# A change to a kernel

A Trainium2 kernel in raw Bass. Each change is traced through the code before it is run; then its result is given, and at the end why.

## The inputs

From the reference program:

~~~python
kernel_name = 'mk_xattn_ffn_d1_seqx_r8_a23d23'
~~~

The reference program's inputs, by name, type and shape:

~~~text
x: float32 [32, 64, 128]
ctx_1024: float32 [32, 64, 128]
fside_BxSx3_0: float32 [32, 64, 3]
L0_xattn_Wq: float32 [128, 128]
L0_xattn_bq: float32 [128]
L0_xattn_Wk: float32 [128, 128]
L0_xattn_bk: float32 [128]
L0_xattn_Wv: float32 [128, 128]
L0_xattn_bv: float32 [128]
L0_xattn_Wo: float32 [128, 128]
L0_xattn_bo: float32 [128]
L0_xattn_dist_emb: float32 [33, 16]
L0_ffn_gate_wi: float32 [128, 512]
L0_ffn_gate_bi: float32 [512]
L0_ffn_gate_wo: float32 [512, 128]
L0_ffn_gate_bo: float32 [128]
L0_ffn_exp_wi: float32 [8, 128, 512]
L0_ffn_exp_bi: float32 [8, 512]
L0_ffn_exp_wo: float32 [8, 512, 128]
L0_ffn_exp_bo: float32 [8, 128]
~~~

## The kernel

This version passes the check below. Parts that the changes do not touch are left out, as marked.

~~~python
from contextlib import ExitStack
import numpy as np
import concourse.bass as bass
from concourse import mybir
F32 = mybir.dt.float32
BF16 = mybir.dt.bfloat16
I32 = mybir.dt.int32
U32 = mybir.dt.uint32
ALU = mybir.AluOpType
ACT = mybir.ActivationFunctionType
AX = mybir.AxisListType
P = 128
SELU_ALPHA = 1.6732632423543772
SELU_SCALE = 1.0507009873554805
EPS = 1e-5
TWO_ONES = float(np.array([0x3F803F80], np.uint32).view(np.float32)[0])
MAX_DIST = 5.0
CAND = 32
CAP = 128
PRODUCTS = [(0, 0), (0, 1), (0, 2), (1, 0), (1, 1), (2, 0)]
def build(nc, x, ctx_in, pos, Wq, bq, Wk, bk, Wv, bv, Wo, bo, emb, g_wi, g_bi, g_wo, g_bo, e_wi, e_bi, e_wo, e_bo, out):
    B, L, D = x.shape
    BINS1, H = emb.shape
    NB = BINS1 - 1
    HD = D // H
    T = B * L // P
    F = g_wi.shape[1]
    FC = F // P
    E = e_wi.shape[0]
    NG = 4
    TG = T // NG
    GTOK = TG * P
    BG = GTOK // L
    JB = P // NB
    IB = L // JB
    HP = H // 2
    NPR = len(PRODUCTS)
    PR_ROWS = 2 * NPR * HD
    BR = 2 * 3
    KR = PR_ROWS + BR
    VW = 2 * HD + 2
    SC = HD ** -0.5
    SLOTS = E * CAP
    NC = T * CAND // P
    XWW = 3 * D + 4 * E
    MAXRI = T * CAND // CAP
    assert (L, D, NB, HD, P // CAND, CAP) == (64, P, 32, 8, TG, P)
    st = ExitStack()
    with st:
        def dram(name, shape, dt):
            return nc.dram_tensor(name, shape, dt, kind="Internal").ap()
        def sb(name, shape, dt, where=st):
            return where.enter_context(nc.sbuf_tensor(name, shape, dt))
        def sem(name):
            return st.enter_context(nc.semaphore(name))
        part_dram = {s: dram(f"part_dram_{s}", [P, NPR, B * L], BF16) for s in "qk"}
        bins_dram = dram("bins_dram", [T, JB, IB, 2, L], BF16)
        X = sb("X", [P, T, D], F32)
# ... lines 59 to 78 left out
        XW = sb("XW", [P, T, XWW], BF16)
# ... lines 80 to 87 left out
        CX = sb("CX", [P, T, D], F32, ab)
        XN = sb("XN", [P, 2, TG, D], F32, ab)
        XCT = sb("XCT", [P, 4, GTOK], F32, ab)
        XT, CT = XCT[:, 0:2, :], XCT[:, 2:4, :]
# ... lines 92 to 95 left out
        KS = sb("KS", [KR, 2, HP, 2, GTOK], BF16, ab)
        QS = sb("QS", [KR, 2, HP, GTOK], BF16, ab)
        rest = sb("rest", [P, GTOK], F32, ab)
        parts = {s: sb(f"parts_{s}", [P, 2, 3, GTOK], BF16, ab) for s in "qk"}
        VD = sb("VD", [P, B, HP, VW], F32, ab)
        BB = sb("BB", [P, 4, IB * P], BF16, ab)
        OH = sb("OH", [P, 2, IB * P], BF16, ab)
# ... lines 103 to 107 left out
        BD = sb("BD", [P, 3, H, JB], BF16, ab)
# ... lines 109 to 111 left out
        PR = CX[:, :, :].rearrange("p (a t) (h k) -> p a (t h) k", a=2, k=L)
        PT = XCT[:, :, :].rearrange("p (a b) (c n) -> p a (b c) n", a=2, n=P)
        mx = sb("mx", [P, 2, H], F32, ab)
        rsum = sb("rsum", [P, H], F32, ab)
        AO = sb("AO", [P, 2, D], F32, ab)
        AOT = sb("AOT", [P, 2, P], F32, ab)
# ... lines 118 to 127 left out
        GT1 = sb("GT1", [P, T, P], BF16)
        XC = sb("XC", [P, NC, XWW], BF16)
        OC = sb("OC", [P, NC, D], F32)
        OCr = sb("OCr", [P, NC, D], F32)
        OC3 = sb("OC3", [P, 3, NC, D], BF16)
        G2 = sb("G2", [P, NC, SLOTS], BF16)
        XN2T = sb("XN2T", [P, T * P], F32)
        SG = sb("SG", [P, 2, FC, GTOK], F32)
        GE = sb("GE", [P, 2, GTOK], F32)
        GR = sb("GR", [P, 2, GTOK], F32)
        LG = sb("LG", [P, TG, D], F32)
# ... lines 139 to 146 left out
        Wr = sb("Wr", [P, T, E], F32)
        Ub = sb("Ub", [P, T], BF16)
        rank = sb("rank", [P, T], F32)
        cnt = sb("cnt", [P, E + 2], F32)
        cnt_i = sb("cnt_i", [P, 2], I32)
        slot = sb("slot", [P, NC, E], F32)
        GT2 = sb("GT2", [P, NC, E, P], BF16)
        XG = sb("XG", [P, SLOTS], F32)
        he = sb("he", [P, 2, FC, CAP], F32)
        hr = sb("hr", [P, 2, FC, CAP], F32)
        SE = sb("SE", [P, E, FC, CAP], F32)
        eb_exp = sb("eb_exp", [P, E, FC], F32)
        eb_lin = sb("eb_lin", [P, E, FC], F32)
        memc = sb("memc", [P, NC, E], BF16)
        wsl = sb("wsl", [P, E], F32)
        Yr = sb("Yr", [P, 2, 2, D], F32)
        Y3 = sb("Y3", [P, 3, E, D], BF16)
        pair = [st.enter_context(nc.psum_tensor(f"pair{i}", [P, 1024], F32)) for i in range(4)]
        bank = [pair[i // 2][:, 512 * (i % 2):512 * (i % 2) + 512] for i in range(8)]
        SPS = [bank[0], bank[1], bank[2], bank[3]]
        PTP = [bank[4], bank[5]]
        OPS, MPS = bank[6], bank[7]
        YB = [OPS, MPS, PTP[1], OPS]
        NY = len(YB)
        LGB = [PTP[0], PTP[1], MPS, SPS[0]]
        d_pos, bins_done, d_binw, oh_done, q_parts, k_parts, s_mm, pool_c = map(sem, (
            "d_pos", "bins_done", "d_binw", "oh_done", "q_parts", "k_parts", "s_mm", "pool_c"))
        pool_const, d_out, var_done, rstd_done, d_small, xn_done, xb_done = map(sem, (
            "pool_const", "d_out", "var_done", "rstd_done", "d_small", "xn_done", "xb_done"))
        var2_done, rstd2_done, d_watt, d_tab, ct_tr, k_mm, v_mm, ct_ev = map(sem, (
            "var2_done", "rstd2_done", "d_watt", "d_tab", "ct_tr", "k_mm", "v_mm", "ct_ev"))
        k_hi, v_ev, xt_tr, q_mm, xt_ev, q_hi, bcol_ready, df_done = map(sem, (
            "k_hi", "v_ev", "xt_tr", "q_mm", "xt_ev", "q_hi", "bcol_ready", "df_done"))
        f_done, sq_done, d2_clamped, sqrt_done, near_done, edge_done, ge_done, d_gate = map(sem, (
            "f_done", "sq_done", "d2_clamped", "sqrt_done", "near_done", "edge_done", "ge_done", "d_gate"))
        d_ew, ao_tr, wo_mm, aot_ev, sub_done, exp_done, pv_mm, p_tr = map(sem, (
            "d_ew", "ao_tr", "wo_mm", "aot_ev", "sub_done", "exp_done", "pv_mm", "p_tr"))
        pt_ev, n2_tr, n2_ev, consts2, h_mm, sg_done, cnt_done, xc_mm = map(sem, (
            "pt_ev", "n2_tr", "n2_ev", "consts2", "h_mm", "sg_done", "cnt_done", "xc_mm"))
        xc_ev, g1_tr, xg_mm, xg_ev, g2_tr, gt2_ev, eh_mm = map(sem, (
            "xc_ev", "g1_tr", "xg_mm", "xg_ev", "g2_tr", "gt2_ev", "eh_mm"))
        se_done, he_done, dve_c, bd_zero, wq_scaled, k_r, q_r, bd_ready = map(sem, (
            "se_done", "he_done", "dve_c", "bd_zero", "wq_scaled", "k_r", "q_r", "bd_ready"))
        x2_done, mv2_done, n2_done, ao_done, lg_mm, lg_ev, rank_mm, cnt_half = map(sem, (
            "x2_done", "mv2_done", "n2_done", "ao_done", "lg_mm", "lg_ev", "rank_mm", "cnt_half"))
        dve_outer, g1_done, slot_mm, dve_inner, g2_done, ws_mm = map(sem, (
            "dve_outer", "g1_done", "slot_mm", "dve_inner", "g2_done", "ws_mm"))
        wsl_done, hr_done, y_mm, yb_done, y3_done, sc_mm, oc3_done = map(sem, (
            "wsl_done", "hr_done", "y_mm", "yb_done", "y3_done", "sc_mm", "oc3_done"))
        shift_done, p0_done, p1_done, p2_done, x2r_done, eb_mm, eb_row = map(sem, (
            "shift_done", "p0_done", "p1_done", "p2_done", "x2r_done", "eb_mm", "eb_row"))
        mem_mm, mem_ev, y0_done, yr_done, gt1_ev, eo_scaled, g1_zero, vs_done, w3_done = map(sem, (
            "mem_mm", "mem_ev", "y0_done", "yr_done", "gt1_ev", "eo_scaled", "g1_zero", "vs_done", "w3_done"))
        gb_mm, gb_ready, back_mm, d_watt2, d_bo, base_ready, base_rows = map(sem, (
            "gb_mm", "gb_ready", "back_mm", "d_watt2", "d_bo", "base_ready", "base_rows"))
        rsum_done, stats_done, vd_zero = map(sem, ("rsum_done", "stats_done", "vd_zero"))
        d_cx = [sem(f"d_cx{g}") for g in range(NG)]
        d_x = [sem(f"d_x{g}") for g in range(NG)]
        x_back = [sem(f"x_back{q}") for q in range(NC)]
        d_bb = [sem(f"d_bb{i}") for i in range(4)]
        d_part = {s: [sem(f"d_{s}part{i}") for i in range(2)] for s in "qk"}
        d_stack = {s: [sem(f"d_{s}stack{i}") for i in range(2)] for s in "qk"}
        STORES = 3
        STACKS = {"k": 2, "q": 1}
        def chain(eng, s, first=0):
            n = [0]
            def link(ins):
                n[0] += 1
                ins.then_inc(s, 1)
                eng.wait_ge(s, first + n[0])
            return link, n
        xt_dram = x.rearrange("b l d -> (b l) d").rearrange("(t p) d -> p t d", p=P)
        cx_dram = ctx_in.rearrange("b l d -> (b l) d").rearrange("(t p) d -> p t d", p=P)
# ... lines 220 to 222 left out
        tiles = lambda g: slice(TG * g, TG * (g + 1))
        block = st.enter_context(nc.Block())
        @block.sync
        def _(sp):
# ... lines 227 to 231 left out
            for g in range(NG):
                sp.dma_start(X[:, tiles(g), :], xt_dram[:, tiles(g), :]).then_inc(d_x[g], 16)
            def store_bins():
                sp.wait_ge(bins_done, 1)
                for b2 in range(2):
                    sp.dma_start(bins_dram[:, :, :, b2, :].rearrange("t j i m -> (j i) t m"), binv[b2 * L:(b2 + 1) * L, :, :]).then_inc(d_binw, 16)
            def spread_bins(t):
                if t == 0:
                    sp.wait_ge(d_binw, 32)
                if t >= 4:
                    sp.wait_ge(oh_done, t - 3)
                sp.dma_start(BB[:, t % 4, :], bins_dram[t].rearrange("j i b m -> j (i b m)").unsqueeze(1).broadcast_to([JB, NB, IB * P])
                             ).then_inc(d_bb[t % 4], 16)
            def store_parts(s, g):
                sp.wait_ge({"q": q_parts, "k": k_parts}[s], g + 1)
                now = slice(GTOK * g, GTOK * (g + 1))
                dst, src = part_dram[s][:, :, now], parts[s][:, g % 2]
                for first, last in ((0, 3), (3, 5), (5, 6)):
                    if s == "k":
                        take = src[:, 0:last - first, :]
                    else:
                        i = PRODUCTS[first][0]
                        take = src[:, i:i + 1, :].broadcast_to([P, last - first, GTOK])
                    sp.dma_start(dst[:, first:last, :], take).then_inc(d_part[s][g % 2], 16)
# ... lines 256 to 282 left out
            for t in range(4, T):
# ... lines 284 to 290 left out
                if t == TG + 2:
                    sp.dma_start(w_gi[:, :], g_wi).then_inc(d_gate, 16)
                    sp.dma_start(w_go[:, :, :], g_wo.rearrange("(c p) h -> p c h", p=P)).then_inc(d_gate, 16)
                    sp.dma_start(gbi[:, :], g_bi.rearrange("(c p) -> p c", p=P), allow_slow_non_contiguous=True).then_inc(d_gate, 16)
                    sp.dma_start(gbo_b[:, :], row(g_bo).broadcast_to([P, D])).then_inc(d_gate, 16)
                if t >= T - E:
                    e = t - (T - E)
                    sp.dma_start(w_ei[:, e, :], e_wi[e]).then_inc(d_ew, 16)
                    sp.dma_start(w_eo[:, e, :, :], e_wo[e].rearrange("(c p) h -> p c h", p=P)).then_inc(d_ew, 16)
            sp.dma_start(ebi[:, :, :], e_bi.rearrange("e (c p) -> p e c", p=P), allow_slow_non_contiguous=True).then_inc(d_ew, 16)
            sp.dma_start(ebo_rows[1:2, :, :], e_bo.rearrange("(a e) h -> a e h", a=1)).then_inc(d_ew, 16)
            sp.wait_ge(cnt_done, 1)
            outer = sp.value_load(cnt_i[0:1, 0:1], min_val=1, max_val=P // CAND)
            for g in range(NG):
                sp.wait_ge(x_back[g], outer)
                sp.dma_start(out_dram[:, tiles(g), :], X[:, tiles(g), :]).then_inc(d_out, 16)
            sp.wait_ge(d_out, 16 * NG)
        @block.gpsimd
        def _(pool):
# ... lines 310 to 342 left out
            pool.wait_ge(xn_done, NG)
            nc.gpsimd.tensor_tensor(X[:, :, :], X[:, :, :], bo_b[:, :].unsqueeze(1).broadcast_to([P, T, D]), ALU.add).then_inc(xb_done, 1)
            pool.wait_ge(xb_done, 1)
            for g in range(NG):
                pool.wait_ge(var2_done, g + 1)
                nc.gpsimd.tensor_tensor(rstd[:, tiles(g)], vare[:, tiles(g)], half_neg[:, tiles(g)], ALU.pow).then_inc(rstd2_done, 1)
            pool.wait_ge(mv2_done, T)
            nc.gpsimd.memset(G1[:, :, :].rearrange("p t n -> p (t n)").bitcast(F32), 0.0).then_inc(g1_zero, 1)
# ... lines 351 to 360 left out
            link(nc.gpsimd.tensor_copy(w3[1], Wr[:, :, :]))
            nc.gpsimd.tensor_tensor(w3[2], Wr[:, :, :], w3[1], ALU.subtract).then_inc(w3_done, 1)
        @block.scalar
        def _(act):
# ... lines 365 to 367 left out
            for g in range(NG):
                act.dma_start(CX[:, tiles(g), :], cx_dram[:, tiles(g), :]).then_inc(d_cx[g], 16)
                if g == 0:
                    for i, w in ((1, Wk), (2, Wv)):
# ... lines 372 to 377 left out
            def base_values(a, c):
                nc.scalar.activation(QS[PR_ROWS:KR, a, c:c + 2, :], base_m[:, c:c + 2].unsqueeze(2).broadcast_to([BR, 2, GTOK]),
                                     ACT.Copy).then_inc(base_rows, 1)
            def evac_ct(g):
                act.wait_ge(ct_tr, g + 1)
                if g >= 2:
                    act.wait_ge(k_mm, g - 1)
                    act.wait_ge(v_mm, g - 1)
                nc.scalar.activation(CT[:, g % 2, :].rearrange("p (b i j) -> p b i j", b=BG, j=JB),
                                     PTP[g % 2][:, :].rearrange("p (b j i) -> p b i j", b=BG, j=JB), ACT.Copy).then_inc(ct_ev, 1)
            def k_first(g):
                act.wait_ge(k_mm, g + 1)
                if g >= 2:
                    act.wait_ge(d_part["k"][g % 2], 16 * STORES * (g // 2))
                nc.scalar.activation(parts["k"][:, g % 2, 0, :], bank[g][:, :], ACT.Identity, bias=bcols[:, 1:2]).then_inc(k_hi, 1)
            def values(g):
                act.wait_ge(v_mm, g + 1)
                for h2 in range(2):
                    q = slice(h2 * L, (h2 + 1) * L)
                    nc.scalar.activation(VD[q, BG * g:BG * (g + 1), :, h2 * HD:(h2 + 1) * HD],
                                         (OPS, MPS)[g % 2][q, :].rearrange("p (b c d) -> p b c d", b=BG, c=HP), ACT.Copy).then_inc(v_ev, 1)
            def layer_norm(src, dst, g, done):
                for t in range(TG * g, TG * g + TG):
                    last = nc.scalar.activation(dst(t), src[:, t, :], ACT.Identity, scale=rstd[:, t:t + 1], bias=shift[:, t:t + 1])
                last.then_inc(done, 1)
            def ln_group(g):
                act.wait_ge(d_x[g], 16)
                act.wait_ge(shift_done, 1)
                if g >= 2:
                    act.wait_ge(xt_tr, g - 1)
                layer_norm(X, lambda t: XN[:, g % 2, t % TG, :], g, xn_done)
            def norm2(g):
                act.wait_ge(shift_done, g + 2)
                layer_norm(X, lambda t: XN2[:, t, :], g, n2_done)
            def evac_xt(g):
                act.wait_ge(xt_tr, g + 1)
                if g >= 2:
                    act.wait_ge(q_mm, g - 1)
                nc.scalar.activation(XT[:, g % 2, :], PTP[g % 2][:, :], ACT.Copy).then_inc(xt_ev, 1)
            def q_first(g):
                act.wait_ge(q_mm, g + 1)
                if g >= 2:
                    act.wait_ge(d_part["q"][g % 2], 16 * STORES * (g // 2))
                nc.scalar.activation(parts["q"][:, g % 2, 0, :], bank[g][:, :], ACT.Identity, bias=bcols[:, 3:4]).then_inc(q_hi, 1)
            evac_ct(0)
            evac_ct(1)
# ... lines 424 to 456 left out
            def aot(t):
                act.wait_ge(ao_tr, t + 1)
                if t >= 2:
                    act.wait_ge(wo_mm, t - 1)
                nc.scalar.activation(AOT[:, t % 2, :], MPS[:, 0:P], ACT.Identity, bias=bcols[:, 2:3]).then_inc(aot_ev, 1)
            def first_part(g):
                act.wait_ge(n2_done, g + 1)
                nc.scalar.activation(XW[:, tiles(g), 0:D], XN2[:, tiles(g), :], ACT.Copy).then_inc(p0_done, 1)
            def second_part(g):
                act.wait_ge(x2r_done, g + 1)
                nc.scalar.activation(XW[:, tiles(g), D:2 * D], x2r[:, :, :], ACT.Copy).then_inc(p1_done, 1)
            def evac_n2(g):
                act.wait_ge(n2_tr, g + 1)
                if g == 0:
                    act.wait_ge(s_mm, T)
                nc.scalar.activation(XN2T[:, GTOK * g:GTOK * (g + 1)], PTP[g % 2][:, :], ACT.Copy).then_inc(n2_ev, 1)
            for t in range(T):
                act.wait_ge(sub_done, t + 1)
# ... lines 475 to 514 left out
            for i in range(2):
                act.wait_ge(eb_mm, i + 1)
                nc.scalar.activation(ebo_rows[0:1, 4 * i:4 * i + 4, :].rearrange("a e h -> a (e h)"), SPS[2 + i][0:1, :], ACT.Copy).then_inc(eb_row, 1)
            act.wait_ge(consts2, 2)
            act.wait_ge(cnt_done, 1)
            outer = act.value_load(cnt_i[0:1, 0:1], min_val=1, max_val=P // CAND)
            inner = act.value_load(cnt_i[0:1, 1:2], min_val=1, max_val=MAXRI)
            with act.Fori(0, outer) as ro:
                for q in range(NC):
                    act.wait_ge(xc_mm, ro * NC + q + 1)
                    nc.scalar.activation(XC[:, q, :], bank[q][:, 0:XWW], ACT.Copy).then_inc(xc_ev, 1)
                for half in range(2):
                    act.wait_ge(g1_tr, ro * 2 + half + 1)
                    nc.scalar.activation(GT1[:, half * (T // 2):(half + 1) * (T // 2), :].rearrange("p t n -> p (t n)"),
                                         PTP[half][:, :].bitcast(BF16), ACT.Copy).then_inc(gt1_ev, 1)
                with act.Fori(ro * inner, ro * inner + inner) as k:
                    for i in range(2):
                        act.wait_ge(xg_mm, k * 2 + i + 1)
                        nc.scalar.activation(XG[:, i * 512:(i + 1) * 512], (OPS, MPS)[i][:, :], ACT.Copy).then_inc(xg_ev, 1)
                    def weigh(i):
                        if i == 0:
                            act.wait_ge(wsl_done, k + 1)
                        act.wait_ge(y_mm, k * NY + i + 1)
                        for j in range(2):
                            e = 2 * i + j
                            last = nc.scalar.activation(Y3[:, 0, e, :], YB[i][:, j * D:(j + 1) * D], ACT.Identity, scale=wsl[:, e:e + 1])
                        last.then_inc(y0_done, 1)
# ... lines 542 to 555 left out
        def _(dve):
# ... lines 557 to 559 left out
            dve.wait_ge(d_pos, 48)
            nc.vector.tensor_tensor(df, posq[:, :, :].unsqueeze(2).broadcast_to([P, T, L, 3]), posk, ALU.subtract).then_inc(df_done, 1)
            for g in range(NG):
                dve.wait_ge(d_x[g], 16)
# ... lines 564 to 571 left out
            link(last)
            nc.vector.tensor_scalar(vare[:, :], mv[:, :, 1], EPS, None, ALU.add).then_inc(var_done, 1)
            dve.wait_ge(d_watt2, 32)
            nc.vector.tensor_scalar(w_q[:, :], w_att[:, 0, :], SC, None, ALU.mult).then_inc(wq_scaled, 1)
# ... lines 576 to 579 left out
            def split(s, g, first_step=False):
                hi, bias, done_r = ((k_hi, bcols[:, 1:2], k_r), (q_hi, bcols[:, 3:4], q_r))[s == "q"]
                dve.wait_ge(hi, g + 1)
                p3 = parts[s][:, g % 2]
                nc.vector.scalar_tensor_tensor(out=rest[:, :], in0=bank[g][:, :], scalar=bias, in1=p3[:, 0, :],
                                               op0=ALU.add, op1=ALU.subtract).then_inc(done_r, 1)
                if first_step:
                    return
                split_end(s, g)
            def split_end(s, g):
                done_r, done = ((k_r, k_parts), (q_r, q_parts))[s == "q"]
                p3 = parts[s][:, g % 2]
                dve.wait_ge(done_r, g + 1)
                link(nc.vector.tensor_copy(p3[:, 1, :], rest[:, :]))
                nc.vector.tensor_tensor(p3[:, 2, :], rest[:, :], p3[:, 1, :], ALU.subtract).then_inc(done, 1)
                dve.wait_ge(done, g + 1)
            def shifts(ts):
                return nc.vector.scalar_tensor_tensor(out=shift[:, ts], in0=mv[:, ts, 0], scalar=-1.0, in1=rstd[:, ts], op0=ALU.mult, op1=ALU.mult)
            dve.wait_ge(rstd_done, 1)
            shifts(slice(0, T)).then_inc(shift_done, 1)
            dve.wait_ge(shift_done, 1)
            split("k", 0)
            dve.wait_ge(sqrt_done, 1)
            link(nc.vector.tensor_scalar(dv, dv, NB / MAX_DIST, float(NB), ALU.mult, ALU.min))
            nc.vector.tensor_scalar(rt, dv, 2.0 ** 23, -2.0 ** 23, ALU.add, ALU.add).then_inc(near_done, 1)
            dve.wait_ge(d_tab, 48)
            link(nc.vector.tensor_tensor(tab[:, :], tab[:, :], tab_last[:, :], ALU.subtract))
# ... lines 607 to 615 left out
            link(nc.vector.tensor_tensor(dv, sm, d2, ALU.is_gt))
            nc.vector.tensor_tensor(binv[:, :, :], rt, dv, ALU.subtract).then_inc(bins_done, 1)
            split("q", 0)
            split("k", 1)
# ... lines 620 to 634 left out
            def one_hot(t):
                dve.wait_ge(d_bb[t % 4], 16 * (t // 4 + 1))
                if t >= 2:
                    dve.wait_ge(s_mm, t - 1)
                nc.vector.tensor_scalar(OH[:, t % 2, :], BB[:, t % 4, :], bin_id[:, 0:1], None, ALU.is_equal).then_inc(oh_done, 1)
            def shifts2(g):
                dve.wait_ge(rstd2_done, g + 1)
                shifts(tiles(g)).then_inc(shift_done, 1)
            def parts2(g):
                dve.wait_ge(p0_done, g + 1)
                nc.vector.tensor_tensor(x2r[:, :, :], XN2[:, tiles(g), :], XW[:, tiles(g), 0:D], ALU.subtract).then_inc(x2r_done, 1)
            def parts2_end(g):
                dve.wait_ge(x2r_done, g + 1)
                dve.wait_ge(p1_done, g + 1)
                nc.vector.tensor_tensor(XW[:, tiles(g), 2 * D:3 * D], x2r[:, :, :], XW[:, tiles(g), D:2 * D], ALU.subtract).then_inc(p2_done, 1)
                dve.wait_ge(p2_done, g + 1)
            def after_attention(r, t):
                if r is not None:
                    dve.wait_ge(wo_mm, r + 1)
                    nc.vector.tensor_tensor(X[:, r, :], X[:, r, :], MPS[:, P:2 * P], ALU.add).then_inc(x2_done, 1)
                if t is not None:
                    dve.wait_ge(pv_mm, t + 1)
# ... lines 657 to 669 left out
                if r is not None:
                    dve.wait_ge(stats_done, r + 1)
                    nc.vector.bn_aggr(mv[:, r, :], stats[:, r, :]).then_inc(mv2_done, 1)
                    if r % TG == TG - 1:
                        dve.wait_ge(mv2_done, r + 1)
                        g = r // TG
                        nc.vector.tensor_scalar(vare[:, tiles(g)], mv[:, tiles(g), 1], EPS, None, ALU.add).then_inc(var2_done, 1)
            dve.wait_ge(pool_const, 4)
            split("q", 1)
# ... lines 679 to 684 left out
            for t in range(T):
# ... lines 686 to 692 left out
                nc.vector.tensor_tensor(PR[:, t % 2].rearrange("p h (i k) -> p h i k", i=2), rows,
                                        mx[:, t % 2].unsqueeze(2).unsqueeze(3).broadcast_to([P, H, 2, L // 2]), ALU.subtract).then_inc(sub_done, 1)
                if t + 2 < T:
                    one_hot(t + 2)
# ... lines 697 to 706 left out
                if t == 9:
                    dve.wait_ge(d_gate, 64)
                    nc.vector.tensor_scalar(w_go[:, :, :], w_go[:, :, :], SELU_SCALE, None, ALU.mult)
                    nc.vector.tensor_scalar(gb_exp[:, :], gbi[:, :], float(np.log(SELU_ALPHA)), None, ALU.add).then_inc(consts2, 1)
            after_attention(None, T - 1)
            after_attention(T - 2, None)
            dve.wait_ge(pool_const, 5)
            def gate_logits(g, us, n, o):
                dve.wait_ge(lg_mm, n)
                nc.vector.tensor_tensor(LG[:, us, :], o[:, :].rearrange("p (t h) -> p t h", t=TG)[:, us, :],
                                        gbo_b[:, :].unsqueeze(1).broadcast_to([P, us.stop - us.start, D]), ALU.add).then_inc(lg_ev, 1)
                dve.wait_ge(lg_ev, n)
            def maxima(g, us):
                for u in range(us.start, us.stop):
                    last = nc.vector.max(v8[:, TG * g + u, :], LG[:, u, :])
                link(last)
            def places_of_maxima(g, us):
                for u in range(us.start, us.stop):
                    last = nc.vector.max_index(i8[:, TG * g + u, :], v8[:, TG * g + u, :], LG[:, u, :])
                return last
            every = slice(0, TG)
            def choose():
                ts = slice(0, T)
                e_ = lambda a: a[:, :].unsqueeze(1).broadcast_to([P, T, E])
                link(nc.vector.tensor_copy(i2f[:, ts, :], i8[:, ts, 0:2]))
                for k_ in range(2):
                    last = nc.vector.tensor_tensor(eq[:, k_, ts], i2f[:, ts, k_:k_ + 1].broadcast_to([P, T, E]), e_(exp_iota), ALU.is_equal)
                link(last)
                link(nc.vector.tensor_tensor(XW[:, ts, 3 * D + 3 * E:], eq[:, 0, ts], eq[:, 1, ts], ALU.add))
                nc.vector.reduce_max(Ub[:, ts], XW[:, ts, 3 * D + 3 * E:], AX.X).then_inc(f_done, 1)
                link(nc.vector.tensor_tensor(vs[:, ts], v8[:, ts, 0], v8[:, ts, 1], ALU.add))
                nc.vector.reciprocal(vs[:, ts], vs[:, ts]).then_inc(vs_done, 1)
            for g in range(NG):
                for c in range(FC):
# ... lines 741 to 744 left out
                    nc.vector.scalar_tensor_tensor(out=SG[:, g % 2, c, :], in0=GE[:, n % 2, :], scalar=SELU_ALPHA,
                                                   in1=GR[:, n % 2, :], op0=ALU.min, op1=ALU.add).then_inc(sg_done, 1)
                    if n == 1:
                        after_attention(T - 1, None)
# ... lines 749 to 754 left out
                if g == 0:
                    dve.wait_ge(gb_mm, 1)
                    nc.vector.tensor_tensor(gbo_b[:, :], gbo_b[:, :], OPS[:, 0:D], ALU.add).then_inc(gb_ready, 1)
                    dve.wait_ge(gb_ready, 1)
                    shifts2(NG - 1)
                    parts2(NG - 2)
                    dve.wait_ge(d_ew, 16 * (2 * E + 2))
                    nc.vector.tensor_scalar(eb_lin[:, :, :], ebi[:, :, :], -SELU_ALPHA, None, ALU.add)
                    nc.vector.tensor_scalar(eb_exp[:, :, :], ebi[:, :, :], float(np.log(SELU_ALPHA)), None, ALU.add).then_inc(consts2, 1)
                    dve.wait_ge(consts2, 2)
                if g >= 1:
# ... lines 766 to 772 left out
                one = slice(u, u + 1)
                gate_logits(NG - 1, one, NG + u, LGB[u])
                maxima(NG - 1, one)
                last = places_of_maxima(NG - 1, one)
            link(last)
            choose()
            ts = slice(0, T)
            FAR = 4.0 * B * L
            link(nc.vector.tensor_scalar(rank[:, :], Ub[:, :], -FAR, FAR, ALU.mult, ALU.add))
            dve.wait_ge(rank_mm, 1)
            link(nc.vector.tensor_tensor(rank[:, :], rank[:, :], MPS[:, T * E:T * E + T], ALU.add))
            nc.vector.reduce_max(cnt[:, 0:1], MPS[:, T * E + T:T * E + 2 * T], AX.X)
            link(nc.vector.reduce_sum(cnt[:, 2:], MPS[:, 0:T * E].rearrange("p (t e) -> p e t", e=E), AX.X))
            link(nc.vector.reduce_max(cnt[:, 1:2], cnt[:, 2:], AX.X))
            nc.vector.tensor_scalar(cnt[:, 0:1], cnt[:, 0:1], float(CAND - 1), float(CAND), ALU.add, ALU.max)
            link(nc.vector.tensor_scalar(cnt[:, 1:2], cnt[:, 1:2], float(CAP - 1), float(CAP), ALU.add, ALU.max))
            link(nc.vector.tensor_scalar(cnt[:, 1:2], cnt[:, 1:2], float(MAXRI * CAP), None, ALU.min))
            link(nc.vector.tensor_copy(cnt_i[:, :], cnt[:, 0:2]))
            nc.vector.tensor_scalar(cnt_i[:, 0:1], cnt_i[:, 0:1], CAND.bit_length() - 1, None, ALU.logical_shift_right).then_inc(cnt_half, 1)
            nc.vector.tensor_scalar(cnt_i[:, 1:2], cnt_i[:, 1:2], CAP.bit_length() - 1, None, ALU.logical_shift_right).then_inc(cnt_done, 1)
            dve.wait_ge(cnt_half, 1)
            dve.wait_ge(cnt_done, 1)
            outer = dve.value_load(cnt_i[0:1, 0:1], min_val=1, max_val=P // CAND)
            inner = dve.value_load(cnt_i[0:1, 1:2], min_val=1, max_val=MAXRI)
            OSTEPS, ISTEPS = 10, 2
            dve.wait_ge(g1_zero, 1)
            with dve.Fori(0, outer) as ro:
                olink, on = chain(dve, dve_outer, ro * OSTEPS)
                for j in range(TG):
                    last = nc.vector.tensor_tensor(G1[:, j::TG, j * CAND:(j + 1) * CAND],
                                                   rank[:, j::TG].unsqueeze(2).broadcast_to([P, NC, CAND]),
                                                   slot_iota[:, 0:CAND].unsqueeze(1).broadcast_to([P, NC, CAND]), ALU.is_equal)
                last.then_inc(g1_done, 1)
                dve.wait_ge(g1_done, ro + 1)
                olink(nc.vector.tensor_scalar(rank[:, :], rank[:, :], -float(CAND), None, ALU.add))
                olink(nc.vector.memset(OC[:, :, :], 0.0))
                dve.wait_ge(mem_mm, ro + 1)
                nc.vector.tensor_copy(memc[:, :, :], OPS[:, 0:NC * E].rearrange("p (q e) -> p q e", e=E)).then_inc(mem_ev, 1)
                dve.wait_ge(mem_ev, ro + 1)
                olink(nc.vector.tensor_scalar(slot[:, :, :], memc[:, :, :], -FAR, FAR, ALU.mult, ALU.add))
                dve.wait_ge(slot_mm, ro + 1)
                olink(nc.vector.tensor_tensor(slot[:, :, :], slot[:, :, :], MPS[:, 0:NC * E].rearrange("p (q e) -> p q e", e=E), ALU.add))
                with dve.Fori(ro * inner, ro * inner + inner) as k:
                    ilink, inn = chain(dve, dve_inner, k * ISTEPS)
                    for q in range(NC):
                        last = nc.vector.tensor_tensor(G2[:, q, :].rearrange("p (e s) -> p e s", e=E),
                                                       slot[:, q, :].unsqueeze(2).broadcast_to([P, E, CAP]),
                                                       slot_iota[:, :].unsqueeze(1).broadcast_to([P, E, CAP]), ALU.is_equal)
                        last.then_inc(g2_done, 1)
                    dve.wait_ge(g2_done, k * NC + NC)
                    ilink(nc.vector.tensor_scalar(slot[:, :, :], slot[:, :, :], -float(CAP), None, ALU.add))
                    def evac_gt2(q):
                        dve.wait_ge(g2_tr, k * NC + q + 1)
                        nc.vector.tensor_copy(GT2[:, q].rearrange("p e n -> p (e n)"), PTP[q % 2][:, :].bitcast(BF16)).then_inc(gt2_ev, 1)
                    def selu(e):
                        dve.wait_ge(he_done, k * E + e + 1)
                        for c in range(FC // 2, FC):
                            last = nc.vector.tensor_scalar(hr[:, e % 2, c, :], bank[e % 4][:, c * CAP:(c + 1) * CAP],
                                                           eb_lin[:, e, c:c + 1], -SELU_ALPHA, ALU.add, ALU.max)
                        last.then_inc(hr_done, 1)
                        dve.wait_ge(hr_done, k * E + e + 1)
                        nc.vector.scalar_tensor_tensor(out=SE[:, e], in0=he[:, e % 2], scalar=SELU_ALPHA, in1=hr[:, e % 2],
                                                       op0=ALU.min, op1=ALU.add).then_inc(se_done, 1)
                    def weigh_rest(i):
                        dve.wait_ge(y0_done, k * NY + i + 1)
                        for j in range(2):
                            e = 2 * i + j
                            last = nc.vector.scalar_tensor_tensor(out=Yr[:, i % 2, j], in0=YB[i][:, j * D:(j + 1) * D], scalar=wsl[:, e:e + 1],
                                                                  in1=Y3[:, 0, e, :], op0=ALU.mult, op1=ALU.subtract)
                        last.then_inc(yr_done, 1)
                        dve.wait_ge(yr_done, k * NY + i + 1)
                        es = slice(2 * i, 2 * i + 2)
                        nc.vector.tensor_copy(Y3[:, 1, es], Yr[:, i % 2]).then_inc(yb_done, 1)
                        dve.wait_ge(yb_done, k * NY + i + 1)
                        nc.vector.tensor_tensor(Y3[:, 2, es], Yr[:, i % 2], Y3[:, 1, es], ALU.subtract).then_inc(y3_done, 1)
                    evac_gt2(0)
                    evac_gt2(1)
                    dve.wait_ge(ws_mm, k + 1)
                    nc.vector.reduce_sum(wsl[:, :], OPS[:, 0:3 * E].rearrange("p (e s) -> p e s", s=3), AX.X).then_inc(wsl_done, 1)
                    dve.wait_ge(wsl_done, k + 1)
                    evac_gt2(2)
                    selu(0)
                    evac_gt2(3)
                    for e in range(1, E):
                        selu(e)
                        if e % 2 == 1 and e >= 3:
                            weigh_rest((e - 3) // 2)
                    weigh_rest(NY - 1)
                    dve.wait_ge(sc_mm, k + 1)
                    ilink(nc.vector.tensor_tensor(OC[:, :, :], OC[:, :, :], bank[4][:, :].rearrange("p (q h) -> p q h", q=NC), ALU.add))
                    assert inn[0] == ISTEPS, inn
                for i in range(2):
                    qs = slice(2 * i, 2 * i + 2)
                    olink(nc.vector.tensor_copy(OC3[:, 0, qs], OC[:, qs, :]))
                    olink(nc.vector.tensor_tensor(OCr[:, qs, :], OC[:, qs, :], OC3[:, 0, qs], ALU.subtract))
                    olink(nc.vector.tensor_copy(OC3[:, 1, qs], OCr[:, qs, :]))
                    nc.vector.tensor_tensor(OC3[:, 2, qs], OCr[:, qs, :], OC3[:, 1, qs], ALU.subtract).then_inc(oc3_done, 1)
                for q in range(NC):
                    dve.wait_ge(back_mm, ro * NC + q + 1)
                    nc.vector.tensor_tensor(X[:, tiles(q), :], X[:, tiles(q), :], bank[q][:, :].rearrange("p (t h) -> p t h", t=TG), ALU.add).then_inc(x_back[q], 1)
                for q in range(NC):
                    dve.wait_ge(x_back[q], ro + 1)
                assert on[0] == OSTEPS, on
        @block.tensor
        def _(pe):
            mm, tr = nc.tensor.matmul, nc.tensor.transpose
            def ctx_transposes(g):
                pe.wait_ge(d_cx[g], 16)
                if g >= 2:
                    pe.wait_ge(ct_ev, g - 1)
                for u in range(TG):
                    last = tr(PTP[g % 2][:, u * P:(u + 1) * P], CX[:, TG * g + u, :], ident[:, :])
                last.then_inc(ct_tr, 1)
            def project_kv(g):
                pe.wait_ge(ct_ev, g + 1)
                mm(bank[g][:, :], w_att[:, 1, :], CT[:, g % 2, :], start=True, stop=True).then_inc(k_mm, 1)
                if g >= 2:
                    pe.wait_ge(v_ev, 2 * (g - 1))
                wv = w_att[:, 2, :].rearrange("p (c h d) -> p h c d", h=2, d=HD)
                for b in range(BG):
                    for h2 in range(2):
                        last = mm((OPS, MPS)[g % 2][h2 * L:(h2 + 1) * L, b * L:(b + 1) * L],
                                  CT[:, g % 2, b * L:(b + 1) * L], wv[:, h2], start=True, stop=True)
                last.then_inc(v_mm, 1)
# ... lines 897 to 904 left out
            def x_transposes(g):
                pe.wait_ge(xn_done, g + 1)
                if g >= 2:
                    pe.wait_ge(xt_ev, g - 1)
                else:
                    pe.wait_ge(ct_ev, NG)
                for u in range(TG):
                    last = tr(PTP[g % 2][:, u * P:(u + 1) * P], XN[:, g % 2, u, :], ident[:, :])
                last.then_inc(xt_tr, 1)
            def project_q(g):
                pe.wait_ge(xt_ev, g + 1)
                pe.wait_ge(k_r, g + 1)
                mm(bank[g][:, :], w_q[:, :], XT[:, g % 2, :], start=True, stop=True).then_inc(q_mm, 1)
            pe.wait_ge(wq_scaled, 1)
            for g in range(2):
# ... lines 920 to 951 left out
            def p_transposes(t):
                pe.wait_ge(exp_done, t + 1)
                for half in range(2):
                    if t >= 1:
                        pe.wait_ge(pt_ev, 2 * (t - 1) + half + 1)
                    else:
                        pe.wait_ge(xt_ev, NG)
                    for c in range(4):
                        cc = 4 * half + c
                        last = tr(PTP[half][:, c * P:(c + 1) * P], PR[:, t % 2, 2 * cc:2 * cc + 2, :].rearrange("p h k -> p (h k)"), ident[:, :])
                    last.then_inc(p_tr, 1)
            def p_v(t):
                if t >= 1:
                    pe.wait_ge(ao_done, t)
                else:
                    pe.wait_ge(v_ev, 2 * NG)
                for c in range(HP):
                    if c % 4 == 0:
                        pe.wait_ge(pt_ev, 2 * t + c // 4 + 1)
                    for b2 in range(2):
                        last = mm(OPS[b2 * L:(b2 + 1) * L, c * VW:(c + 1) * VW], PT[:, t % 2, c, b2 * L:(b2 + 1) * L],
                                  VD[:, 2 * t + b2, c, :], start=True, stop=True)
                last.then_inc(pv_mm, 1)
            def ao_transpose(t):
                pe.wait_ge(ao_done, t + 1)
                if t >= 1:
                    pe.wait_ge(x2_done, t)
                tr(MPS[:, 0:P], AO[:, t % 2, :], ident[:, :]).then_inc(ao_tr, 1)
            def out_project(t):
                pe.wait_ge(aot_ev, t + 1)
                mm(MPS[:, P:2 * P], AOT[:, t % 2, :], w_att[:, 3, :], start=True, stop=True).then_inc(wo_mm, 1)
            x_transposes(2)
            biases(0)
# ... lines 985 to 990 left out
            def n2_transposes(g):
                pe.wait_ge(n2_done, g + 1)
                if g >= 2:
                    pe.wait_ge(n2_ev, g - 1)
                else:
                    pe.wait_ge(pt_ev, 2 * (T - 1 + g) - 1 + g)
                for u in range(TG):
                    last = tr(PTP[g % 2][:, u * P:(u + 1) * P], XN2[:, TG * g + u, :], ident[:, :])
                last.then_inc(n2_tr, 1)
            def hidden(g, c):
                n = FC * g + c
                if n == 0:
                    pe.wait_ge(d_gate, 64)
                if n in (0, 2):
                    pe.wait_ge(sub_done, T - 1 + n // 2)
                if c == 0:
                    pe.wait_ge(n2_ev, g + 1)
                if n >= 4:
                    pe.wait_ge(sg_done, n - 3)
                mm(SPS[n % 4][:, :], w_gi[:, c * P:(c + 1) * P], XN2T[:, GTOK * g:GTOK * (g + 1)], start=True, stop=True).then_inc(h_mm, 1)
            for t in range(T):
                if t == T - 1:
# ... lines 1013 to 1028 left out
            def gate_correction():
                for c in range(FC):
                    last = mm(OPS[:, 0:D], neg_alpha[:, :], w_go[:, c, :], start=(c == 0), stop=(c == FC - 1))
                last.then_inc(gb_mm, 1)
            def expert_corrections():
                for i in range(2):
                    pe.wait_ge(eo_scaled, i + 1)
                    for c in range(FC // 2):
                        last = mm(SPS[2 + i][0:1, :], neg_alpha[:, 0:1], w_eo[:, 4 * i:4 * i + 4, c, :], start=(c == 0), stop=(c == FC // 2 - 1))
                    last.then_inc(eb_mm, 1)
# ... lines 1039 to 1070 left out
            mm(MPS[:, T * E:T * E + T], lower[:, :], Ub[:, :], start=True, stop=True)
            mm(MPS[:, T * E + T:T * E + 2 * T], ones_bf[:, :], Ub[:, :], start=True, stop=True).then_inc(rank_mm, 1)
            expert_corrections()
            pe.wait_ge(cnt_done, 1)
# ... lines 1075 to 1078 left out
            with pe.Fori(0, outer) as ro:
                pe.wait_ge(g1_done, ro + 1)
                for q in range(NC):
                    for j in range(TG):
                        last = mm(OPS[:, q * E:(q + 1) * E], G1[:, TG * q + j, :], XW[:, TG * q + j, 3 * D + 3 * E:], start=(j == 0), stop=(j == TG - 1))
                last.then_inc(mem_mm, 1)
                def places():
                    pe.wait_ge(mem_ev, ro + 1)
                    for q in range(NC - 1):
                        mm(MPS[:, (q + 1) * E:NC * E].rearrange("p (q e) -> p q e", e=E), ones_bf[:, :],
                           memc[:, q:q + 1, :].broadcast_to([P, NC - 1 - q, E]), start=(q == 0), stop=False, skip_group_check=True)
                    mm(MPS[:, 0:NC * E].rearrange("p (q e) -> p q e", e=E), lower[:, :], memc[:, :, :], start=False, stop=True,
                       skip_group_check=True).then_inc(slot_mm, 1)
                def g1_transposes(half):
                    pb = PTP[half][:, :].bitcast(BF16)
                    for u in range(T // 2):
                        last = tr(pb[:, u * P:(u + 1) * P], G1[:, half * (T // 2) + u, :], ident_bf[:, :])
                    last.then_inc(g1_tr, 1)
# ... lines 1097 to 1104 left out
                with pe.Fori(ro * inner, ro * inner + inner) as k:
                    for q in range(NC):
                        pe.wait_ge(g2_done, k * NC + q + 1)
                        pe.wait_ge(xc_ev, ro * NC + q + 1)
                        for s in range(3):
                            for i in range(2):
# ... lines 1111 to 1114 left out
                    def g2_transposes(q):
                        if q >= 2:
                            pe.wait_ge(gt2_ev, k * NC + q - 1)
                        pb = PTP[q % 2][:, :].bitcast(BF16)
                        for e in range(E):
                            last = tr(pb[:, e * P:(e + 1) * P], G2[:, q, e * CAP:(e + 1) * CAP], ident_bf[:, :])
                        last.then_inc(g2_tr, 1)
                    def hidden(e):
                        if e >= 4:
                            pe.wait_ge(se_done, k * E + e - 3)
                        b = bank[e % 4]
                        for c in range(FC):
                            last = mm(b[:, c * CAP:(c + 1) * CAP], w_ei[:, e, c * P:(c + 1) * P], XG[:, e * CAP:(e + 1) * CAP],
                                      start=True, stop=True)
                        last.then_inc(eh_mm, 1)
                    def output(e):
                        i, j = e // 2, e % 2
                        pe.wait_ge(se_done, k * E + e + 1)
                        if e == 0:
                            pe.wait_ge(wsl_done, k + 1)
                        if e == 4:
                            pe.wait_ge(gt2_ev, k * NC + NC)
                        if e == E - 2:
                            pe.wait_ge(yr_done, k * NY + 1)
                        o = YB[i][:, j * D:(j + 1) * D]
                        mm(o, ones_row[:, :], ebo_rows[:, e, :], start=True, stop=False)
                        for c in range(FC):
                            last = mm(o, SE[:, e, c, :], w_eo[:, e, c, :], start=False, stop=(c == FC - 1))
                        if j == 1:
                            last.then_inc(y_mm, 1)
                    def scatter(i):
                        pe.wait_ge(y3_done, k * NY + i + 1)
                        for q in range(NC):
                            for e in range(2 * i, 2 * i + 2):
                                for s in range(3):
                                    last = mm(PTP[0][:, q * D:(q + 1) * D], GT2[:, q, e, :], Y3[:, s, e, :],
                                              start=(i == 0 and q == 0 and e == 0 and s == 0), stop=(e == E - 1 and s == 2), skip_group_check=True)
                        return last
                    pe.wait_ge(gt1_ev, ro * 2 + 2)
                    g2_transposes(0)
                    g2_transposes(1)
                    pe.wait_ge(xg_ev, k * 2 + 2)
                    hidden(0)
                    for e in range(E):
                        for q in range(NC):
                            last = mm(OPS[:, 3 * e:3 * e + 3], G2[:, q, e * CAP:(e + 1) * CAP],
                                      XC[:, q, 3 * D + e:3 * D + 3 * E:E], start=(q == 0), stop=(q == NC - 1))
                    last.then_inc(ws_mm, 1)
                    g2_transposes(2)
                    hidden(1)
                    g2_transposes(3)
                    for e in range(2, E + 2):
                        if e < E:
                            hidden(e)
                        output(e - 2)
                        if e == E - 1:
                            scatter(0)
                    for i in range(1, NY):
                        last = scatter(i)
                    last.then_inc(sc_mm, 1)
                for q in range(NC):
                    if q % 2 == 0:
                        pe.wait_ge(oc3_done, ro * 2 + q // 2 + 1)
                    for j in range(TG):
                        for s in range(3):
                            last = mm(bank[q][:, j * D:(j + 1) * D], GT1[:, TG * q + j, :], OC3[:, s, q, :], start=(s == 0), stop=(s == 2))
                    last.then_inc(back_mm, 1)
_INS = ['x', 'ctx_1024', 'fside_BxSx3_0', 'L0_xattn_Wq', 'L0_xattn_bq', 'L0_xattn_Wk', 'L0_xattn_bk', 'L0_xattn_Wv',
        'L0_xattn_bv', 'L0_xattn_Wo', 'L0_xattn_bo', 'L0_xattn_dist_emb', 'L0_ffn_gate_wi', 'L0_ffn_gate_bi',
        'L0_ffn_gate_wo', 'L0_ffn_gate_bo', 'L0_ffn_exp_wi', 'L0_ffn_exp_bi', 'L0_ffn_exp_wo', 'L0_ffn_exp_bo']
def kernel(**inputs):
    import numpy as _np
    import concourse.bacc as _bacc
    from concourse import mybir as _mybir
    from concourse.bass_utils import run_bass_kernel_spmd as _run
    nc = _bacc.Bacc("TRN2", target_bir_lowering=False, num_devices=1)
    arrays, args = {}, []
    for name in _INS:
        a = _np.ascontiguousarray(inputs[name])
        arrays[f"in_{name}_dram"] = a
        args.append(nc.dram_tensor(f"in_{name}_dram", a.shape, _mybir.dt.from_np(a.dtype), kind="ExternalInput").ap())
    out = nc.dram_tensor("out_dram", inputs['x'].shape, _mybir.dt.float32, kind="ExternalOutput").ap()
    build(nc, *args, out)
    r = _run(nc, [arrays], core_ids=[0])
    return r.results[0]["out_dram"]
~~~

## The check

Each version is built for the chip and then run in the instruction-level simulator with its race detector on. The run must end, and the outputs must be finite and agree with the reference within bounds. A version can fail by a data race, a semaphore race, a deadlock, NaN or inf, wrong values, a read of memory that it has not written, or a refusal by the build. The simulator fills memory that was never written with NaN and refuses most reads of bytes that still belong to an earlier tile. The race detector takes semaphore waits and drains, with what follows from them, as order. Queue order serves between TensorE's matmuls and transposes, except in the row-tile case below; on another engine it does not order a compute instruction's write after an earlier compute instruction's read, whatever the distance. It also counts as data races, when nothing orders them, two engines on one PSUM bank and 32-partition quadrant, reads included; two matmuls from different row tiles of one tiling mode into one bank and quadrant; and two Pool instructions in which different Q7 cores both read or both write the same 16 partitions, the cores being counted from each operand's start partition. A wait on an engine's compute instruction covers its earlier compute instructions. Most reads of SBUF or PSUM bytes last written under another tensor's name are refused, padding included.

## Change 1, to the kernel above

~~~diff
--- before.py
+++ after.py
@@ -168,6 +168,7 @@
         OPS, MPS = bank[6], bank[7]
         YB = [OPS, MPS, PTP[1], OPS]
         NY = len(YB)
+        SCB = [PTP[0], SPS[0]]
         LGB = [PTP[0], PTP[1], MPS, SPS[0]]
         d_pos, bins_done, d_binw, oh_done, q_parts, k_parts, s_mm, pool_c = map(sem, (
             "d_pos", "bins_done", "d_binw", "oh_done", "q_parts", "k_parts", "s_mm", "pool_c"))
@@ -191,8 +192,9 @@
             "x2_done", "mv2_done", "n2_done", "ao_done", "lg_mm", "lg_ev", "rank_mm", "cnt_half"))
         dve_outer, g1_done, slot_mm, dve_inner, g2_done, ws_mm = map(sem, (
             "dve_outer", "g1_done", "slot_mm", "dve_inner", "g2_done", "ws_mm"))
-        wsl_done, hr_done, y_mm, yb_done, y3_done, sc_mm, oc3_done = map(sem, (
-            "wsl_done", "hr_done", "y_mm", "yb_done", "y3_done", "sc_mm", "oc3_done"))
+        wsl_done, hr_done, y_mm, yb_done, y3_done, sc_mm = map(sem, (
+            "wsl_done", "hr_done", "y_mm", "yb_done", "y3_done", "sc_mm"))
+        oc3_done = [sem(f"oc3_done{half}") for half in range(2)]
         shift_done, p0_done, p1_done, p2_done, x2r_done, eb_mm, eb_row = map(sem, (
             "shift_done", "p0_done", "p1_done", "p2_done", "x2r_done", "eb_mm", "eb_row"))
         mem_mm, mem_ev, y0_done, yr_done, gt1_ev, eo_scaled, g1_zero, vs_done, w3_done = map(sem, (
@@ -794,7 +796,7 @@
             dve.wait_ge(cnt_done, 1)
             outer = dve.value_load(cnt_i[0:1, 0:1], min_val=1, max_val=P // CAND)
             inner = dve.value_load(cnt_i[0:1, 1:2], min_val=1, max_val=MAXRI)
-            OSTEPS, ISTEPS = 10, 2
+            OSTEPS, ISTEPS = 4, 9
             dve.wait_ge(g1_zero, 1)
             with dve.Fori(0, outer) as ro:
                 olink, on = chain(dve, dve_outer, ro * OSTEPS)
@@ -858,15 +860,15 @@
                         if e % 2 == 1 and e >= 3:
                             weigh_rest((e - 3) // 2)
                     weigh_rest(NY - 1)
-                    dve.wait_ge(sc_mm, k + 1)
-                    ilink(nc.vector.tensor_tensor(OC[:, :, :], OC[:, :, :], bank[4][:, :].rearrange("p (q h) -> p q h", q=NC), ALU.add))
+                    for half in range(2):
+                        qs = slice(2 * half, 2 * half + 2)
+                        dve.wait_ge(sc_mm, k * 2 + half + 1)
+                        ilink(nc.vector.tensor_tensor(OC[:, qs, :], OC[:, qs, :], SCB[half][:, :].rearrange("p (q h) -> p q h", q=NC)[:, qs, :], ALU.add))
+                        ilink(nc.vector.tensor_copy(OC3[:, 0, qs], OC[:, qs, :]))
+                        ilink(nc.vector.tensor_tensor(OCr[:, qs, :], OC[:, qs, :], OC3[:, 0, qs], ALU.subtract))
+                        ilink(nc.vector.tensor_copy(OC3[:, 1, qs], OCr[:, qs, :]))
+                        nc.vector.tensor_tensor(OC3[:, 2, qs], OCr[:, qs, :], OC3[:, 1, qs], ALU.subtract).then_inc(oc3_done[half], 1)
                     assert inn[0] == ISTEPS, inn
-                for i in range(2):
-                    qs = slice(2 * i, 2 * i + 2)
-                    olink(nc.vector.tensor_copy(OC3[:, 0, qs], OC[:, qs, :]))
-                    olink(nc.vector.tensor_tensor(OCr[:, qs, :], OC[:, qs, :], OC3[:, 0, qs], ALU.subtract))
-                    olink(nc.vector.tensor_copy(OC3[:, 1, qs], OCr[:, qs, :]))
-                    nc.vector.tensor_tensor(OC3[:, 2, qs], OCr[:, qs, :], OC3[:, 1, qs], ALU.subtract).then_inc(oc3_done, 1)
                 for q in range(NC):
                     dve.wait_ge(back_mm, ro * NC + q + 1)
                     nc.vector.tensor_tensor(X[:, tiles(q), :], X[:, tiles(q), :], bank[q][:, :].rearrange("p (t h) -> p t h", t=TG), ALU.add).then_inc(x_back[q], 1)
@@ -1142,13 +1144,13 @@
                             last = mm(o, SE[:, e, c, :], w_eo[:, e, c, :], start=False, stop=(c == FC - 1))
                         if j == 1:
                             last.then_inc(y_mm, 1)
-                    def scatter(i):
+                    def scatter(i, half):
                         pe.wait_ge(y3_done, k * NY + i + 1)
-                        for q in range(NC):
+                        for q in range(2 * half, 2 * half + 2):
                             for e in range(2 * i, 2 * i + 2):
                                 for s in range(3):
-                                    last = mm(PTP[0][:, q * D:(q + 1) * D], GT2[:, q, e, :], Y3[:, s, e, :],
-                                              start=(i == 0 and q == 0 and e == 0 and s == 0), stop=(e == E - 1 and s == 2), skip_group_check=True)
+                                    last = mm(SCB[half][:, q * D:(q + 1) * D], GT2[:, q, e, :], Y3[:, s, e, :],
+                                              start=(i == 0 and q == 2 * half and e == 0 and s == 0), stop=(e == E - 1 and s == 2), skip_group_check=True)
                         return last
                     pe.wait_ge(gt1_ev, ro * 2 + 2)
                     g2_transposes(0)
@@ -1168,13 +1170,16 @@
                             hidden(e)
                         output(e - 2)
                         if e == E - 1:
-                            scatter(0)
-                    for i in range(1, NY):
-                        last = scatter(i)
-                    last.then_inc(sc_mm, 1)
+                            scatter(0, 0)
+                            scatter(0, 1)
+                    for half in range(2):
+                        for i in range(1, NY - 1):
+                            scatter(i, half)
+                    for half in range(2):
+                        scatter(NY - 1, half).then_inc(sc_mm, 1)
                 for q in range(NC):
                     if q % 2 == 0:
-                        pe.wait_ge(oc3_done, ro * 2 + q // 2 + 1)
+                        pe.wait_ge(oc3_done[q // 2], ro * inner + inner)
                     for j in range(TG):
                         for s in range(3):
                             last = mm(bank[q][:, j * D:(j + 1) * D], GT1[:, TG * q + j, :], OC3[:, s, q, :], start=(s == 0), stop=(s == 2))
~~~

### Trace

1. Hunks in order.
 - `SCB = [PTP[0], SPS[0]]` adds a name for two existing banks, bank[4] and bank[0].
 - `oc3_done` becomes a list of two semaphores.
 - `OSTEPS, ISTEPS` go from 10, 2 to 4, 9.
 - VectorE: the single OC add from bank[4] becomes two adds, from SCB[0] and SCB[1]. The OC3/OCr split moves from after the inner loop to inside it, and raises `oc3_done[half]` once per k.
 - TensorE: `scatter(i, half)` handles q = 0,1 or 2,3 and writes `SCB[half]`.
 - TensorE: the order of the scatter calls changes, and `sc_mm` rises by 2 per k.
 - TensorE: the back projection waits on `oc3_done[q // 2]` for `ro * inner + inner`.

2. Semaphore count and chain constants. One semaphore is added to roughly 140 named ones, below the 256 on the core, of which some are reserved. The `olink` calls left are rank, the OC memset, and slot twice: 4. The `ilink` calls are one for slot plus 4 per half: 1 + 8 = 9. Both asserts hold.

3. Accumulation flags. `YB` has 4 entries and each holds two experts, so E = 8. `scatter(0, 0)` starts at q=0, e=0, s=0 in bank[4]. `scatter(0, 1)` starts at q=2, e=0, s=0 in bank[0]. Each start clears the written-bits of its own 2 KiB bank, on all four quadrants since 128 partitions are written. For q=1 in bank[4] (columns 128:256) and q=3 in bank[0] (columns 384:512), the first matmul has start False, finds the bits clear and overwrites. Later i values add. Half 0 fills columns 0:256 of bank[4] and half 1 fills 256:512 of bank[0]. The VectorE views select `[:, qs, :]` with the same q indices, so only written columns are read. The numbers agree.

4. Is bank[0] free when `scatter(0, 1)` begins? It runs at e = 7, after `hidden(7)` and `output(5)`. Bank[0] is filled by `hidden(0)` and `hidden(4)`. `output(4)`, issued at e = 6, waits `se_done, k * E + e + 1` = 8k+5. That increment comes from `selu(4)`, which follows its own read of bank[0] (through `hr_done`) and its wait on `he_done` for 8k+5. The ScalarE lines that raise `he_done` are left out, but `selu` consumes `he`, which `he_done` announces. `hidden(5..7)` use banks 1, 2 and 3. On the printed lines, bank[0] is idle by then. Bank[4] is guarded as before by `gt2_ev` at `output(4)`.

5. `sc_mm` values. At k = 0, `scatter(3, 0)` gives 1 and `scatter(3, 1)` gives 2. VectorE waits `k * 2 + half + 1`, thus 1 then 2. At k = 1 it is 3 then 4. Matmuls complete in program order, so the value 2k+1 also covers `scatter(1, 0)` and `scatter(2, 0)`, and 2k+2 covers all of half 1. VectorE reading bank[4] while TensorE runs `scatter(3, 1)` in bank[0] involves two different banks, which is allowed.

6. Does the next inner trip overwrite a bank before VectorE has read it? In trip k+1, `g2_transposes(0)` writes bank[4] and `hidden(0)` writes bank[0]. Both come after TensorE's waits `pe.wait_ge(g2_done, k * NC + q + 1)`. The G2 writes of trip k+1 are issued on VectorE after both OC adds of trip k, and a wait on one of its instructions covers its earlier ones. Ordered.

7. OC3 and OCr across trips. The last instruction of each half reads OCr and `OC3[:, 1, qs]`, and VectorE has no wait on its own increment, `oc3_done[half]`. Trip k+1 rewrites them only after `dve.wait_ge(g2_done, k * NC + NC)` on later VectorE instructions, which covers the read. Across ro, the TensorE reads of OC3 finish before `back_mm`, and VectorE waits for that before the next outer trip. Inside a half, every dependent pair is separated by `ilink`.

8. Removed code and its waits. The old OC3 block stood after the only OC add, so the old `oc3_done` first increment already implied that every read of the scatter bank, bank[4], was over. The back projection wrote banks 0 to 3, which the scatter did not use. Now a scatter bank, bank[0], is also the destination of the back projection for q = 0. Which wait separates them?

9. TensorE after the last inner trip, with ro = 0, inner = 1, k = 0: `scatter(3, 0)` raises `sc_mm` to 1, `scatter(3, 1)` raises it to 2. Then q = 0: `pe.wait_ge(oc3_done[q // 2], ro * inner + inner)` is `oc3_done[0] >= 1`. Next it issues `mm(bank[q][:, j * D:(j + 1) * D], ...)` for j = 0..3, which covers columns 0:512 of bank[0], each with start at s = 0.

 VectorE at the same point: half 0 adds from bank[4], makes OC3, and its last `tensor_tensor` raises `oc3_done[0]` to 1. Only afterwards does half = 1 wait `sc_mm >= 2` and issue the `tensor_tensor` whose input is `SCB[1]` = bank[0], columns 256:512.

 Thus `oc3_done[0]` is raised by an instruction that precedes the bank[0] read in VectorE's queue. It says nothing about that read. TensorE's next wait in the loop is at q = 2, on `oc3_done[1]`, which would cover the read, but q = 0 has already written bank[0] by then.

10. Does something else order them? `back_mm` runs the wrong way, from TensorE to VectorE. `gt1_ev`, `xg_ev`, `se_done`, `y3_done` and `gt2_ev` were all met earlier. `y3_done` for i = 3 comes from `weigh_rest(NY - 1)`, before both OC adds. The VectorE wait on `sc_mm` orders the read after `scatter(3, 1)` and not before the back matmuls. The back loop is printed whole and has no other wait. So the VectorE read of bank[0] and the TensorE write of bank[0] are unordered, in all four quadrants.

 The bytes overlap too: j = 2 and j = 3 overwrite columns 256:512, the partial sums that half 1 still has to add. The Trainium skill also calls two engines on one bank and quadrant at once a collision, whatever the addresses. With inner = 2 the wait is `oc3_done[0] >= 2`, and the same gap exists after the last trip. No loop count removes it, since outer is at least 1.

11. Remaining places. q = 1 writes bank[1], which no scatter uses. q = 2, 3 wait `oc3_done[1]`, and banks 2 and 3 are free. Each `oc3_done` semaphore has one incrementing engine and one waiter, so no semaphore race shows. No wait cycle appears: TensorE waits only on values that VectorE reaches without `back_mm`. All operands are legal: VectorE takes one PSUM input per add.

12. Weighing. The flags, counts and inner-loop reuse hold. The unordered pair of step 9 exists on every schedule, in every outer trip. Wrong sums could follow if TensorE wins, but the detector flags the missing order regardless of who wins. The forecast is a data race on bank[0] between the half 1 OC add and the q = 0 back projection.

Verdict before the run: it fails with a data race (chance of passing: 3 in 100).

### Result

The version failed with a data race.

~~~text
PsumBankConflict: PSUM bank conflict (core 0): PE WRITE(pair0) and the earlier DVE READ(pair0) both use PSUM bank 0, partitions 0-31, and nothing orders them: the earlier instruction is DVE instruction #380 and engine PE is only synchronized with DVE instructions through #379.
Prior Instruction I-1683 : DVE TensorTensor wait:S[sc_mm]>=R[DVE_tmp_1680] out=[dt.float32@OC_set+256:[[512, 128], [1, 256]]] in=[dt.float32@OC_set+256:[[512, 128], [1, 256]], dt.float32@pair0_set+256:[[1024, 128], [1, 256]]] op=AluOpType.add  update:S[dve_inner]++1
Current Instruction I-4322 :  PE Matmult wait:S[oc3_done0]>=R[PE_tmp_4319] out=[dt.float32@pair0_set:[[1024, 128], [1, 128]]] in=[dt.bfloat16@OC3_set:[[1536, 128], [1, 128]], dt.bfloat16@GT1_set:[[2048, 128], [1, 128]]] start_tensor_calc=True stop_tensor_calc=False tile_size=(128, 128) tile_position=(0, 0) 
~~~

## Trying a fix

Step 9 found it: I-1683, DVE #380, is the half 1 OC add reading pair0 at +256; I-4322 is the q = 0 back matmul, whose oc3_done0 wait reaches only #379. Its destination must be another bank; bank[0] should be written only after oc3_done[1].

~~~diff
--- before.py
+++ after.py
@@ -170,4 +170,5 @@
         NY = len(YB)
         SCB = [PTP[0], SPS[0]]
+        BKB = [SPS[1], SPS[2], SPS[3], SPS[0]]
         LGB = [PTP[0], PTP[1], MPS, SPS[0]]
         d_pos, bins_done, d_binw, oh_done, q_parts, k_parts, s_mm, pool_c = map(sem, (
@@ -872,5 +873,5 @@
                 for q in range(NC):
                     dve.wait_ge(back_mm, ro * NC + q + 1)
-                    nc.vector.tensor_tensor(X[:, tiles(q), :], X[:, tiles(q), :], bank[q][:, :].rearrange("p (t h) -> p t h", t=TG), ALU.add).then_inc(x_back[q], 1)
+                    nc.vector.tensor_tensor(X[:, tiles(q), :], X[:, tiles(q), :], BKB[q][:, :].rearrange("p (t h) -> p t h", t=TG), ALU.add).then_inc(x_back[q], 1)
                 for q in range(NC):
                     dve.wait_ge(x_back[q], ro + 1)
@@ -1183,5 +1184,5 @@
                     for j in range(TG):
                         for s in range(3):
-                            last = mm(bank[q][:, j * D:(j + 1) * D], GT1[:, TG * q + j, :], OC3[:, s, q, :], start=(s == 0), stop=(s == 2))
+                            last = mm(BKB[q][:, j * D:(j + 1) * D], GT1[:, TG * q + j, :], OC3[:, s, q, :], start=(s == 0), stop=(s == 2))
                     last.then_inc(back_mm, 1)
 _INS = ['x', 'ctx_1024', 'fside_BxSx3_0', 'L0_xattn_Wq', 'L0_xattn_bq', 'L0_xattn_Wk', 'L0_xattn_bk', 'L0_xattn_Wv',
~~~

Now q = 0 and 1 write banks 1 and 2, last read before y3_done reached its final count, and q = 3 writes bank[0] after oc3_done[1], raised behind the half 1 add. VectorE reads the same rotated list. The next outer trip is held by g1_done, which follows all x_back waits. No count or space changes. What remains is a second fault that the first hid, perhaps around left-out lines; that seems unlikely. Chance of passing: 90 in 100.

The patched version passed the check.

The run confirms that the patched lines pass together, though not on a chip. The patch cures the fault and adds no wait: q = 0 and 1 can still start before half 1 is read. No part of the change is given up, and the printed lines show no other place to mend. That the ScalarE reads of banks 1 and 2 are over before q = 0 and 1 write them rests in part on the left-out ScalarE lines that raise `he_done`; the run found no missing order there. "Its destination must be another bank" is too strong: a wait on `oc3_done[1]` before q = 0 would also order the pair, at the cost of that overlap.

## Why change 1 failed

The rule is printed in the check and matches the PSUM page of the Trainium skill: two engines on one bank and quadrant need order, whatever the columns. Before the change the scatter used only bank[4], apart from banks 0 to 3, and `oc3_done` followed the whole OC add.

A chip could be harmed (not run): if the two accesses meet in time, the skill describes a collision error with wrong data.

The trace in hindsight. Steps 9 and 10 decided it and hold: the first finds no order in the q = 0 wait, and the second rightly closes the other semaphores. The recount of steps 2, 4 and 5 holds too: `OSTEPS` 4, `ISTEPS` 9, `sc_mm` values 2k+1 and 2k+2, and `output(4)` waiting for 8k+5. The first pair reported has disjoint columns (0:128 against 256:512), so the overlap of bytes in step 10 belongs to later matmuls, as that step says with j = 2 and 3. Step 4 leaned in part on left-out ScalarE lines for `he_done`; the patched version keeps those bank[0] scatters and passed, which settles that doubt for the simulator only. Step 11's reason for finding no wait cycle is true only within one outer trip: `g1_done` of a later outer trip is raised after VectorE has waited for the `back_mm` values of the trip before. TensorE raises those before it waits on that `g1_done`, so there is still no cycle.

To carry over. When an accumulation is split over a second PSUM bank and one completion semaphore becomes one per half, check each later writer of that new bank that is on another engine than the reader and in a quadrant that was read: its write must be ordered after the last read there, by a wait on that read, by a wait on a compute instruction or a drain that the reader's engine issues after it, or by a chain of waits that starts from one of these. A semaphore raised before that read, as `oc3_done[0]` is here, does not give this order.
